# A change to a kernel

A Trainium2 kernel in Tile for eight cores. Each change is traced through the code before it is run; then its result is given, and at the end why.

## The inputs

From the reference program:

~~~python
kernel_name = 'mk_decoder_postln_d1_seqx_r8_08af9e'
~~~

The reference program's inputs, by name, type and shape, before any split over the cores:

~~~text
x: bfloat16 [2, 256, 512]
ctx_4096: bfloat16 [2, 512, 512]
L0_attn_A_log: bfloat16 [512, 16]
L0_attn_D: bfloat16 [512]
L0_attn_x_proj_w: bfloat16 [48, 512]
L0_attn_dt_proj_w: bfloat16 [512, 16]
L0_attn_dt_proj_b: bfloat16 [512]
L0_xattn_Wq: bfloat16 [512, 4096]
L0_xattn_Wk: bfloat16 [512, 1024]
L0_xattn_Wv: bfloat16 [512, 1024]
L0_xattn_Wo: bfloat16 [4096, 512]
L0_xattn_q_norm_w: bfloat16 [128]
L0_xattn_k_norm_w: bfloat16 [128]
L0_ffn_W_gate: bfloat16 [512, 8]
L0_ffn_b_gate: bfloat16 [8]
L0_ffn_W_e: bfloat16 [8, 512, 512]
L0_ffn_b_e: bfloat16 [8, 512]
~~~

## The kernel

This version passes the check below.

~~~python
from concourse import mybir
import concourse.bass as bass
BF = mybir.dt.bfloat16
FH = mybir.dt.float16
F32 = mybir.dt.float32
U32 = mybir.dt.uint32
I32 = mybir.dt.int32
ET = mybir.EngineType
ACT = mybir.ActivationFunctionType
ALU = mybir.AluOpType
RG = [list(range(8))]
def input_shard_spec():
    quad = ("core_b", "hbm")
    return {
        "x": ("core_a", None, None),
        "ctx_4096": ("core_a", None, None),
        "L0_attn_A_log": (quad, None),
        "L0_attn_D": (quad,),
        "L0_attn_dt_proj_w": (quad, None),
        "L0_attn_dt_proj_b": (quad,),
        "L0_xattn_Wq": (None, quad),
        "L0_xattn_Wk": (None, quad),
        "L0_xattn_Wv": (None, quad),
        "L0_xattn_Wo": (quad, None),
    }
BANK = 2048
LIMIT = 3600.0
class Pinned:
    def __init__(self, tc, engine):
        self.tc, self.engine, self.pinning, self.last = tc, engine, True, None
    def __getattr__(self, name):
        fn = getattr(self.engine, name)
        def call(*args, **kwargs):
            ins = fn(*args, **kwargs)
            if self.pinning:
                self.tc.keep_in_program_order(ins)
                if self.last is not None:
                    self.tc.add_manual_dep(
                        ins.ins, self.last.ins.name,
                        mybir.DependencyInfo(mybir.DependencyClass.NoSync, mybir.DependencyReason.DATA),
                        reason="program order")
                self.last = ins
            return ins
        return call
    def release(self):
        self.pinning, self.last = False, None
def kernel(tc, ins, outs):
    nc = tc.nc
    V, S, P, T, SY = (Pinned(tc, e) for e in (nc.vector, nc.scalar, nc.gpsimd, nc.tensor, nc.sync))
    with tc.sbuf_pool(name="cst", bufs=1) as cst, tc.sbuf_pool(name="wrk", bufs=2) as wrk, \
            tc.psum_pool(name="ps", bufs=1) as ps:
        def bank(name, first, n=1, shape=(128, 512), dt=F32):
            return ps.tile(list(shape), dt, name=name, tag="bank%d_%d" % (first, n), bufs=n, offset=first * BANK)
        def misc(name, shape=(128, 512), dt=F32):
            return bank(name, 6, 2, shape, dt)
        def sb(shape, dt, name, tag=None):
            return cst.tile(list(shape), dt, name=name, tag=tag or name, bufs=1)
        def flat(ap):
            return ap.rearrange("p a b -> p (a b)")
        def after(dma, ins_):
            tc.add_manual_dep(dma.ins, ins_.ins.name,
                              mybir.DependencyInfo(mybir.DependencyClass.Sync, mybir.DependencyReason.DATA),
                              reason="load order")
        nc.scalar.preload_act_table_set("natural_log_exp_and_others")
        x_sb = sb([128, 2, 512], BF, "x_sb")
        for t in range(2):
            SY.dma_start(out=x_sb[:, t], in_=ins["x"][0, t * 128:(t + 1) * 128, :])
        xpw = sb([48, 512], BF, "xpw")
        SY.dma_start(out=xpw[:], in_=ins["L0_attn_x_proj_w"][:, :])
        dtw = sb([128, 16], BF, "dtw")
        S.dma_start(out=dtw[:], in_=ins["L0_attn_dt_proj_w"][:, :])
        alog = sb([128, 16], BF, "alog")
        S.dma_start(out=alog[:], in_=ins["L0_attn_A_log"][:, :])
        dtb = sb([1, 128], BF, "dtb")
        S.dma_start(out=dtb[:], in_=ins["L0_attn_dt_proj_b"][:].unsqueeze(0))
        dvec = sb([128, 1], BF, "dvec")
        SY.dma_start(out=dvec[:], in_=ins["L0_attn_D"][:].unsqueeze(1))
        qnw = sb([128, 1], BF, "qnw")
        SY.dma_start(out=qnw[:], in_=ins["L0_xattn_q_norm_w"][:].unsqueeze(1))
        knw = sb([128, 1], BF, "knw")
        SY.dma_start(out=knw[:], in_=ins["L0_xattn_k_norm_w"][:].unsqueeze(1))
        ctx = sb([128, 4, 512], BF, "ctx")
        SY.dma_start(out=ctx[:], in_=ins["ctx_4096"][0].rearrange("(t p) d -> p t d", p=128))
        wk = sb([128, 4, 256], BF, "wk")
        SY.dma_start(out=wk[:], in_=ins["L0_xattn_Wk"].rearrange("(k p) c -> p k c", p=128))
        wv = sb([128, 4, 256], BF, "wv")
        SY.dma_start(out=wv[:], in_=ins["L0_xattn_Wv"].rearrange("(k p) c -> p k c", p=128))
        wq = sb([128, 4, 1024], BF, "wq")
        SY.dma_start(out=wq[:], in_=ins["L0_xattn_Wq"].rearrange("(k p) c -> p k c", p=128))
        wo = sb([128, 8, 512], BF, "wo")
        wg = sb([128, 4, 8], BF, "wg")
        bg = sb([1, 8], BF, "bg")
        be = sb([8, 512], BF, "be")
        we = sb([128, 8, 4, 512], BF, "we")
        def load_expert(e, dep=None):
            d = SY.dma_start(out=we[:, e], in_=ins["L0_ffn_W_e"][e].rearrange("(k p) h -> p k h", p=128))
            if dep is not None:
                after(d, dep)
        load_expert(0)
        load_expert(1)
        onesb = sb([128, 256], BF, "onesb")
        V.memset(onesb[:], 1.0)
        eps5 = sb([128, 1], F32, "eps5")
        V.memset(eps5[:], 1e-5)
        kep = sb([128, 1], F32, "kep")
        V.memset(kep[:], 128e-6)
        kel = sb([128, 1], F32, "kel")
        V.memset(kel[:], 128e-11)
        quart = sb([1, 128], BF, "quart")
        V.memset(quart[:], 0.25)
        qep = sb([4, 1], F32, "qep")
        V.memset(qep[:], 1e-11)
        ident = sb([128, 128], BF, "ident")
        P.memset(ident[:], 1.0)
        P.affine_select(out=ident[:], in_=ident[:], pattern=[[-1, 128]], compare_op=ALU.is_equal,
                        fill=0.0, base=0, channel_multiplier=1)
        e1 = sb([128, 128, 16], FH, "e1")
        for c in range(4):
            P.tensor_copy(e1[:, c * 32:(c + 1) * 32, :],
                          ident[:, c * 32:(c + 1) * 32].unsqueeze(2).to_broadcast([128, 32, 16]))
        da = [sb([128, 8, 130], F32, "da%d" % c) for c in range(2)]
        ub = [[sb([128, 8, 130], FH, "ub%d%d" % (hf, c)) for c in range(2)] for hf in range(2)]
        for c in range(2):
            P.memset(da[c][:, :, 0:2], 0.0)
            P.memset(ub[0][c][:, :, 0:2], 0.0)
            P.memset(ub[1][c][:, :, 0:1], 0.0)
        fold = sb([128, 256], FH, "fold")
        P.memset(fold[:], 1.0)
        P.affine_select(out=fold[:], in_=fold[:], pattern=[[-16, 256]], compare_op=ALU.is_ge,
                        fill=0.0, base=2048, channel_multiplier=1)
        P.affine_select(out=fold[:], in_=fold[:], pattern=[[16, 256]], compare_op=ALU.is_ge,
                        fill=0.0, base=15 - 2048, channel_multiplier=-1)
        def warm(n, first, cols=256):
            w_ps = bank("warm", first, 1, (128, cols))
            for _ in range(n):
                T.matmul(w_ps[:], lhsT=onesb[:, 0:128], rhs=onesb[:, 0:cols], start=True, stop=True)
        warm(8, 5)
        pid = nc.vector.partition_id()
        identh = sb([128, 128], FH, "identh")
        V.tensor_copy(identh[:], ident[:])
        amat = sb([128, 16], F32, "amat")
        S.activation(amat[:], alog[:], ACT.Exp)
        amh = sb([128, 16], FH, "amh")
        S.mul(amh[:], amat[:], -1.0)
        ea = sb([128, 128, 16], FH, "ea")
        def build_ea(eng, c):
            eng.tensor_tensor(ea[:, c * 32:(c + 1) * 32, :],
                              identh[:, c * 32:(c + 1) * 32].unsqueeze(2).to_broadcast([128, 32, 16]),
                              amh[:].unsqueeze(1).to_broadcast([128, 32, 16]), ALU.mult)
        xT_ps = bank("xT_ps", 0, 1, (128, 4, 256), BF)
        xT = sb([128, 4, 256], BF, "xT")
        def turn_x(t):
            for k in range(4):
                T.transpose(xT_ps[:, k, t * 128:(t + 1) * 128], x_sb[:, t, k * 128:(k + 1) * 128], ident[:])
        def take_x(t):
            V.tensor_copy(xT[:, :, t * 128:(t + 1) * 128], xT_ps[:, :, t * 128:(t + 1) * 128])
        dtwT_ps = bank("dtwT_ps", 2, 1, (16, 128), BF)
        dtwT = sb([16, 128], BF, "dtwT")
        w2_ps = bank("w2_ps", 3, 1, (128, 4, 128))
        w2 = sb([128, 4, 128], FH, "w2")
        wp_ps = misc("wp_ps", (128, 4, 48), BF)
        turn_x(0)
        T.transpose(dtwT_ps[:], dtw[:], ident[:])
        S.copy(dtwT[:], dtwT_ps[:])
        turn_x(1)
        take_x(0)
        for k in range(4):
            T.matmul(w2_ps[:, k, :], lhsT=xpw[0:16, k * 128:(k + 1) * 128], rhs=dtwT[:], start=True, stop=True)
        S.copy(w2[:], w2_ps[:])
        take_x(1)
        for k in range(4):
            T.transpose(wp_ps[:, k, :], xpw[:, k * 128:(k + 1) * 128], ident[0:48, 0:48])
        wB = sb([128, 4, 8, 16], BF, "wB")
        wC = sb([128, 4, 8, 16], BF, "wC")
        V.tensor_copy(wB[:], wp_ps[:, :, 16:32].unsqueeze(2).to_broadcast([128, 4, 8, 16]))
        z_ps = bank("z_ps", 5, 1, (128, 256))
        for k in range(4):
            T.matmul(z_ps[:], lhsT=w2[:, k, :], rhs=xT[:, k, :], start=k == 0, stop=False)
        T.matmul(z_ps[:], lhsT=dtb[:], rhs=onesb[0:1, :], start=False, stop=True)
        xo = sb([128, 256], BF, "xo")
        V.tensor_copy(xo[:], xT[:, bass.ds(pid % 4, 1), :].rearrange("p a f -> p (a f)"))
        build_ea(V, 0)
        build_ea(V, 1)
        V.tensor_copy(wC[:], wp_ps[:, :, 32:48].unsqueeze(2).to_broadcast([128, 4, 8, 16]))
        za = sb([128, 256], F32, "za")
        dt = sb([128, 256], FH, "dt")
        u = sb([128, 256], FH, "u")
        def steps(hf):
            r = slice(hf * 128, hf * 128 + 128)
            S.activation(za[:, r], z_ps[:, r], ACT.Abs)
            S.activation(za[:, r], za[:, r], ACT.Exp, scale=-1.0)
            S.activation(za[:, r], za[:, r], ACT.Ln, bias=1.0)
        def steps_v(hf):
            r = slice(hf * 128, hf * 128 + 128)
            V.scalar_tensor_tensor(dt[:, r], z_ps[:, r], 0.0, za[:, r], ALU.max, ALU.add)
            V.tensor_tensor(u[:, r], dt[:, r], xo[:, r], ALU.mult)
        bc_ps = bank("bc_ps", 4, 1, (128, 2, 256))
        def project_bc(i, w):
            for k in range(4):
                T.matmul(bc_ps[:, i, :], lhsT=w[:, k].rearrange("p a b -> p (a b)"), rhs=xT[:, k, :],
                         start=k == 0, stop=k == 3)
        bcs = sb([128, 2, 256], FH, "bcs")
        steps(0)
        project_bc(0, wB)
        project_bc(1, wC)
        steps_v(0)
        S.copy(bcs[:, 0], bc_ps[:, 0])
        steps(1)
        tsl = [slice(hf * 128, hf * 128 + 128) for hf in range(2)]
        da_ps, ub_ps, us, h, hc, y_ps = {}, {}, {}, {}, {}, {}
        def mm_da(hf, c):
            da_ps[hf, c] = ps.tile([128, 1024], F32, name="da_ps", tag="da", bufs=1, offset=0)
            for q in range(8):
                g = c * 8 + q
                T.matmul(da_ps[hf, c][:, q * 128:(q + 1) * 128], lhsT=flat(ea[:, g * 8:(g + 1) * 8, :]),
                         rhs=dt[:, tsl[hf]], start=True, stop=True)
        def mm_ub(hf, c):
            ub_ps[hf, c] = ps.tile([128, 1024], F32, name="ub_ps", tag="ub", bufs=1, offset=2 * BANK)
            for q in range(8):
                g = c * 8 + q
                T.matmul(ub_ps[hf, c][:, q * 128:(q + 1) * 128], lhsT=flat(e1[:, g * 8:(g + 1) * 8, :]),
                         rhs=u[:, tsl[hf]], start=True, stop=True)
        def decay(hf, c):
            S.activation(da[c][:, :, 2:130], da_ps[hf, c][:].rearrange("p (a b) -> p a b", a=8), ACT.Exp)
        def us_copy(hf, c):
            us[hf, c] = wrk.tile([128, 8, 128], FH, name="us")
            S.copy(flat(us[hf, c][:]), ub_ps[hf, c][:])
        def drive(eng, hf, c, direct=False):
            if hf:
                eng.tensor_copy(ub[hf][c][:, :, 1:2], h[0, c][:, :, 129:130])
            src = ub_ps[hf, c][:].rearrange("p (a b) -> p a b", a=8) if direct else us[hf, c][:]
            eng.tensor_tensor(ub[hf][c][:, :, 2:130], src,
                              bcs[:, 0:1, tsl[hf]].to_broadcast([128, 8, 128]), ALU.mult)
        def scan(hf, c):
            h[hf, c] = sb([128, 8, 130], FH, "h%d%d" % (hf, c))
            V.tensor_tensor_scan(flat(h[hf, c][:]), flat(da[c][:]), flat(ub[hf][c][:]), 0.0, ALU.mult, ALU.add)
        def read(eng, hf, c):
            hc[hf, c] = wrk.tile([128, 8, 128], FH, name="hc")
            eng.tensor_tensor(hc[hf, c][:], h[hf, c][:, :, 2:130],
                              bcs[:, 1:2, tsl[hf]].to_broadcast([128, 8, 128]), ALU.mult)
        def mm_y(hf, c):
            if c == 0:
                y_ps[hf] = bank("y_ps", 4, 1, (128, 128))
            for q in range(8):
                g = c * 8 + q
                T.matmul(y_ps[hf][:], lhsT=fold[:, 128 - g * 8:256 - g * 8], rhs=hc[hf, c][:, q, :],
                         start=g == 0, stop=g == 15)
        d1 = sb([128, 1], F32, "d1")
        sg = [sb([128, 8, 128], FH, "sg%d" % hf) for hf in range(2)]
        def exchange1(hf):
            s_own = sb([128, 128], FH, "s_own%d" % hf)
            V.scalar_tensor_tensor(s_own[:], xo[:, tsl[hf]], d1[:], y_ps[hf][:], ALU.mult, ALU.add)
            with tc.collective(replica_groups=RG, shared_outs=[sg[hf][:]], sems=1) as cc:
                (recv,) = cc.sems
                cc.remote_dma_broadcast_einops(sg[hf][:], s_own[:], remote_sem=recv, repeat="R p f -> S p R f")
                cc.wait_inc(recv, 16, acquire=[sg[hf][:]])
        cT = sb([128, 4, 512], BF, "cT")
        cT_ps = {}
        def mm_cT(k):
            cT_ps[k] = misc("cT_ps", (128, 512), BF)
            for t in range(4):
                T.transpose(cT_ps[k][:, t * 128:(t + 1) * 128], ctx[:, t, k * 128:(k + 1) * 128], ident[:])
        def cp_cT(k):
            S.copy(cT[:, k, :], cT_ps[k][:])
        kT = sb([128, 2, 768], FH, "kT")
        ksq = sb([128, 2, 768], BF, "ksq")
        vv = sb([128, 6, 2, 129], BF, "vv")
        rk = sb([128, 6, 2], F32, "rk")
        wqk = sb([128, 1], F32, "wqk")
        gate = sb([128, 1], F32, "gate")
        for c in (2, 3):
            build_ea(P, c)
        P.tensor_tensor(wqk[:], qnw[:], knw[:], ALU.mult)
        wsq = sb([128, 1], F32, "wsq")
        P.tensor_tensor(wsq[:], wqk[:], wqk[:], ALU.mult)
        identf = sb([128, 128], F32, "identf")
        P.tensor_copy(identf[:], ident[:])
        wb = sb([128, 128], F32, "wb")
        P.tensor_copy(wb[:], wsq[:].to_broadcast([128, 128]))
        zrow = sb([1, 258], BF, "zrow")
        P.memset(zrow[:], 0.0)
        mch = sb([128, 1], FH, "mch")
        P.memset(mch[:], 1.0 / 512)
        mcb = sb([128, 1], BF, "mcb")
        P.memset(mcb[:], 1.0 / 512)
        mean1 = sb([128, 128], FH, "mean1")
        P.memset(mean1[:], 1.0 / 512)
        mean1b = sb([128, 128], BF, "mean1b")
        P.memset(mean1b[:], 1.0 / 512)
        qcol = sb([128, 7], BF, "qcol")
        P.memset(qcol[:], 0.0)
        P.memset(qcol[:, 3:4], 1.0 / 128)
        qrow = sb([4, 4, 128], FH, "qrow")
        P.memset(qrow[:], 1.0)
        P.affine_select(out=qrow[:], in_=qrow[:], pattern=[[-1, 4], [0, 128]], compare_op=ALU.is_equal,
                        fill=0.0, base=0, channel_multiplier=1)
        erow = sb([8, 4, 2, 64], BF, "erow")
        P.memset(erow[:], 1.0)
        P.affine_select(out=erow[:], in_=erow[:], pattern=[[-2, 4], [-1, 2], [0, 64]], compare_op=ALU.is_equal,
                        fill=0.0, base=0, channel_multiplier=1)
        sel = sb([128, 2, 2, 2, 16], FH, "sel")
        P.memset(sel[:], 0.0)
        idv = identh[:].rearrange("p (b r t) -> p b r t", b=2, r=4)
        selv = sb([128, 2, 16], FH, "selv")
        P.tensor_add(selv[:], idv[:, :, 0], idv[:, :, 1])
        P.tensor_add(selv[:], selv[:], idv[:, :, 2])
        for hh in range(2):
            P.tensor_add(sel[:, hh, :, hh, :], selv[:], idv[:, :, 3])
        stk = sb([128, 64], FH, "stk")
        P.tensor_add(stk[:], identh[:, 0:64], identh[:, 64:128])
        iota = sb([128, 8], F32, "iota")
        for e in range(8):
            P.memset(iota[:, e:e + 1], float(e))
        for j in range(2):
            P.memset(vv[:, :, j, 128:129], 1.0)
        def warmer(n):
            warm(n, 5)
        def scale_keys(i0, i1, r, bias):
            ks = misc("ks_ps", (128, i1 - i0, 2))
            for i in range(i0, i1):
                for j in range(2):
                    T.matmul(ks[:, i - i0, j:j + 1], lhsT=ksq[:, j, i * 128:(i + 1) * 128],
                             rhs=qcol[:, 3:4], start=True, stop=True)
            S.activation(r[:], ks[:], ACT.Ln, scale=128.0, bias=bias)
            S.activation(rk[:, i0:i1], r[:], ACT.Exp, scale=-0.5, bias=gate[:])
        s4, ssq, xc, vr = {}, {}, {}, {}
        def arrive(hf):
            s4[hf] = sb([128, 4, 128], FH, "s4_%d" % hf)
            cp = V.tensor_copy(s4[hf][:], sg[hf][:, bass.ds((pid // 4) * 4, 4), :])
            return cp
        sm = {}
        def small(name, shape, off):
            if not sm:
                sm[0] = bank("sm_ps", 4)
            return sm[0][0:shape[0], off // 4:off // 4 + shape[1]]
        def mm_mean(hf):
            mu_ps = small("mu_ps", (128, 128), 1024) if hf else misc("mu_ps", (128, 128))
            for k in range(4):
                T.matmul(mu_ps[:], lhsT=mean1[:], rhs=s4[hf][:, k, :], start=k == 0, stop=k == 3)
            mu = wrk.tile([128, 128], FH, name="mu")
            S.copy(mu[:], mu_ps[:])
            return mu
        def centre(hf, mu):
            xc[hf] = sb([128, 4, 128], FH, "xc%d" % hf)
            V.tensor_tensor(xc[hf][:], s4[hf][:], mu[:].unsqueeze(1).to_broadcast([128, 4, 128]), ALU.subtract)
            ssq[hf] = wrk.tile([128, 4, 128], BF, name="ssq")
        def mm_k(j):
            k_ps = misc("k_ps")
            for k in range(4):
                T.matmul(k_ps[:], lhsT=wk[:, k, j * 128:(j + 1) * 128], rhs=cT[:, k, :], start=k == 0, stop=k == 3)
            S.copy(kT[:, j, 0:512], k_ps[:])
        v_ps = {}
        def mm_v(t):
            v_ps[t] = bank("v_ps", 2 + t % 2, 1, (128, 2, 128))
            for k in range(4):
                T.matmul(flat(v_ps[t][:]), lhsT=cT[:, k, t * 128:(t + 1) * 128], rhs=wv[:, k, :],
                         start=k == 0, stop=k == 3)
            S.copy(vv[:, t, :, 0:128], v_ps[t][:])
        mm_ub(0, 0)
        mm_da(0, 0)
        decay(0, 0)
        S.copy(bcs[:, 1], bc_ps[:, 1])
        unsafe = sb([1, 1], I32, "unsafe")
        wm_ps = misc("wm_ps", (128, 128))
        T.matmul(wm_ps[:], lhsT=wb[:], rhs=identf[:], start=True, stop=True)
        wm = sb([128, 1], F32, "wm")
        drive(V, 0, 0, direct=True)
        steps_v(1)
        scan(0, 0)
        mm_ub(0, 1)
        mm_da(0, 1)
        us_copy(0, 1)
        decay(0, 1)
        mm_cT(0)
        mm_ub(1, 0)
        read(P, 0, 0)
        drive(V, 0, 1)
        us_copy(1, 0)
        mm_da(1, 0)
        cp_cT(0)
        scan(0, 1)
        drive(P, 1, 0)
        mm_ub(1, 1)
        us_copy(1, 1)
        decay(1, 0)
        mm_y(0, 0)
        read(V, 0, 1)
        mm_y(0, 1)
        drive(V, 1, 1)
        V.tensor_scalar_add(d1[:], dvec[:], 1.0)
        V.reduce_max(wm[:], wm_ps[:], axis=mybir.AxisListType.X)
        exchange1(0)
        mm_cT(1)
        mm_da(1, 1)
        decay(1, 1)
        cp_cT(1)
        mm_cT(2)
        cp_cT(2)
        mm_cT(3)
        cp_cT(3)
        scan(1, 0)
        read(P, 1, 0)
        mm_k(0)
        cp0 = arrive(0)
        mu0 = mm_mean(0)
        mm_k(1)
        P.tensor_tensor(ksq[:, 0, 0:512], kT[:, 0, 0:512], kT[:, 0, 0:512], ALU.mult)
        P.tensor_tensor(ksq[:, 1, 0:512], kT[:, 1, 0:512], kT[:, 1, 0:512], ALU.mult)
        scan(1, 1)
        mm_y(1, 0)
        centre(0, mu0)
        d = SY.dma_start(out=wo[:], in_=ins["L0_xattn_Wo"].rearrange("(h p) c -> p h c", p=128))
        after(d, cp0)
        load_expert(2)
        qh = sb([128, 2, 2, 4, 128], FH, "qh")
        q_ps, qs, qsq, var_ps = {}, {}, {}, {}
        def mm_q(hf, j, heads=range(4)):
            if heads[0] == 0:
                q_ps[j] = misc("q_ps", (128, 4, 128))
            for hh in heads:
                for k in range(4):
                    T.matmul(q_ps[j][:, hh, :], lhsT=wq[:, k, (4 * j + hh) * 128:(4 * j + hh + 1) * 128],
                             rhs=xc[hf][:, k, :], start=k == 0, stop=k == 3)
        def mm_var(hf):
            ps_ = small("var_ps", (128, 256), 0)
            for k in range(4):
                T.matmul(ps_[0:1, 0:128], lhsT=mcb[:], rhs=ssq[hf][:, k, :], start=k == 0, stop=k == 3)
            for k in range(4):
                T.matmul(ps_[:, 128:129], lhsT=ssq[hf][:, k, :], rhs=mcb[:], start=k == 0, stop=k == 3)
            var_ps[hf] = ps_
        def take_var(hf):
            vr[hf] = sb([1, 128], BF, "vr%d" % hf)
            V.tensor_scalar_mul(vr[hf][:], var_ps[hf][0:1, 0:128], 1e-6)
            ke = sb([128, 1], F32, "ke%d" % hf)
            V.tensor_scalar(ke[:], var_ps[hf][:, 128:129], 128e-6, 128e-11, ALU.mult, ALU.add)
            return ke
        def latent_rs(hf, ke):
            rs = sb([128, 1], F32, "rs%d" % hf)
            S.activation(rs[:], ke[:], ACT.Ln, scale=1 / 128e-6)
            S.activation(rs[:], rs[:], ACT.Exp, scale=-0.5)
            return rs
        def square_q(j):
            qsq[j] = wrk.tile([128, 4, 128], BF, name="qsq")
            S.activation(qsq[j][:], q_ps[j][:], ACT.Square)
        def take_q(j):
            qs[j] = wrk.tile([128, 4, 128], FH, name="qs")
            V.tensor_scalar_mul(qs[j][:], q_ps[j][:], wqk[:])
        rq = {}
        def mm_qn(hf, j, where=None):
            qn_ps = where or misc("qn_ps", (4, 128))
            for hh in range(4):
                T.matmul(qn_ps[:], lhsT=qcol[:, 3 - hh:7 - hh], rhs=qsq[j][:, hh, :], start=hh == 0, stop=False)
            T.matmul(qn_ps[:], lhsT=onesb[0:1, 0:4], rhs=vr[hf][:], start=False, stop=True)
            qn = wrk.tile([4, 128], F32, name="qn")
            S.activation(qn[:], qn_ps[:], ACT.Ln, bias=qep[:])
            rq[j] = wrk.tile([4, 128], FH, name="rq")
            S.activation(rq[j][:], qn[:], ACT.Exp, scale=-0.5)
        def norm_q(hf, j, where=None):
            rq_ps = where or misc("rq_ps", (128, 4, 128))
            for hh in range(4):
                T.matmul(rq_ps[:, hh, :], lhsT=qrow[:, hh, :], rhs=rq[j][:], start=True, stop=True)
            V.tensor_tensor(qh[:, hf, j], qs[j][:], rq_ps[:], ALU.mult)
        def latent_k(hf):
            off = 512 + hf * 128
            k_ps = misc("kl_ps", (128, 2, 128))
            for j in range(2):
                for k in range(4):
                    T.matmul(k_ps[:, j, :], lhsT=wk[:, k, j * 128:(j + 1) * 128], rhs=xc[hf][:, k, :],
                             start=k == 0, stop=k == 3)
            V.tensor_copy(kT[:, :, off:off + 128], k_ps[:])
            V.tensor_tensor(ksq[:, :, off:off + 128], kT[:, :, off:off + 128], kT[:, :, off:off + 128], ALU.mult)
        def latent_v(hf, rs):
            vl_ps = misc("vl_ps", (128, 2, 128))
            for k in range(4):
                T.matmul(flat(vl_ps[:]), lhsT=xc[hf][:, k, :], rhs=wv[:, k, :], start=k == 0, stop=k == 3)
            V.tensor_scalar_mul(vv[:, 4 + hf, :, 0:128], vl_ps[:], rs[:])
        def latent_scale(hf, ke):
            rl = wrk.tile([128, 1, 2], F32, name="rl")
            scale_keys(4 + hf, 5 + hf, rl, ke[:])
        oT = sb([128, 2, 8, 128], FH, "oT")
        o_ps, pts = {}, {}
        def mm_s(hf, j, i):
            s_ps = bank("s_ps", 0, 2)
            T.matmul(s_ps[:], lhsT=kT[:, j, i * 128:(i + 1) * 128],
                     rhs=qh[:, hf, j].rearrange("p a b -> p (a b)"), start=True, stop=True)
            pt = wrk.tile([128, 4, 128], BF, name="pt", bufs=4)
            S.activation(flat(pt[:]), s_ps[:], ACT.Exp, scale=rk[:, i, j:j + 1])
            pts[hf, j, i] = pt
        def mm_o(hf, j, i):
            if i == 0:
                o_ps[hf, j] = ps.tile([128, 2, 512], F32, name="o_ps", tag="o%d" % j, bufs=1,
                                      offset=(2 + 2 * j) * BANK)
                for a in range(2):
                    T.matmul(o_ps[hf, j][:, a, 0:258], lhsT=zrow[:, 0:128], rhs=zrow[:], start=True, stop=False)
            for hh in range(4):
                o = o_ps[hf, j][:, hh // 2, (hh % 2) * 129:(hh % 2) * 129 + 129]
                T.matmul(o, lhsT=pts[hf, j, i][:, hh, :], rhs=vv[:, i, j, :], start=False, stop=i == 5 and hh % 2 == 1)
        def attend(seq):
            prev = None
            for cur in seq:
                mm_s(*cur)
                if prev is not None:
                    mm_o(*prev)
                prev = cur
            return prev
        on = {}
        def normalise(hf, j):
            o = o_ps[hf, j][:, :, 0:258].rearrange("p a (b c) -> p a b c", b=2)
            rd = wrk.tile([128, 2, 2, 1], F32, name="rd")
            V.reciprocal(rd[:], o[:, :, :, 128:129])
            on[hf, j] = wrk.tile([128, 2, 2, 128], FH, name="on")
            for a in range(2):
                V.tensor_tensor(on[hf, j][:, a], o[:, a, :, 0:128], rd[:, a].to_broadcast([128, 2, 128]), ALU.mult)
        def turn(hf, j):
            t_ps = misc("oT_ps", (128, 4, 128), FH)
            for hh in range(4):
                T.transpose(t_ps[:, hh, :], on[hf, j][:, hh // 2, hh % 2, :], identh[:])
            V.tensor_copy(oT[:, hf, 4 * j:4 * j + 4, :], t_ps[:])
        part = sb([128, 2, 512], FH, "part")
        w_ps = {}
        def project(hf, j, heads=range(4)):
            if j == 0 and heads[0] == 0:
                w_ps[hf] = misc("w_ps")
            for hq in (4 * j + hh for hh in heads):
                T.matmul(w_ps[hf][:], lhsT=oT[:, hf, hq, :], rhs=wo[:, hq, :], start=hq == 0, stop=hq == 7)
        S.activation(ssq[0][:], xc[0][:], ACT.Square)
        read(V, 1, 1)
        mm_q(0, 0, range(0, 2))
        mm_y(1, 1)
        V.tensor_scalar(gate[:], wm[:], LIMIT / 128, -1e4, ALU.is_gt, ALU.mult)
        V.tensor_scalar(unsafe[:], wm[0:1, :], LIMIT / 128, None, ALU.is_gt)
        exchange1(1)
        mm_q(0, 0, range(2, 4))
        square_q(0)
        mm_var(0)
        mm_q(0, 1)
        ke0 = take_var(0)
        take_q(0)
        square_q(1)
        mm_qn(0, 0, small("qn_ps", (4, 128), 1536))
        mm_v(0)
        cp1 = arrive(1)
        for e in range(3, 8):
            load_expert(e, cp1 if e == 3 else None)
        SY.dma_start(out=wg[:], in_=ins["L0_ffn_W_gate"].rearrange("(k p) e -> p k e", p=128))
        SY.dma_start(out=bg[:], in_=ins["L0_ffn_b_gate"][:].unsqueeze(0))
        SY.dma_start(out=be[:], in_=ins["L0_ffn_b_e"][:, :])
        rt = sb([128, 4, 2], F32, "rt")
        scale_keys(0, 4, rt, kep[:])
        uns = nc.values_load(unsafe[:], min_val=0, max_val=1)
        mu1 = mm_mean(1)
        take_q(1)
        norm_q(0, 0, bank("rq0_ps", 5, 1, (128, 4, 128)))
        mm_v(1)
        mm_qn(0, 1, small("qn_ps", (4, 128), 1536))
        centre(1, mu1)
        mm_q(1, 0, range(0, 2))
        mm_s(0, 0, 0)
        mm_v(2)
        V.tensor_tensor(ssq[1][:], xc[1][:], xc[1][:], ALU.mult)
        norm_q(0, 1, bank("rq1_ps", 5, 1, (128, 4, 128)))
        mm_q(1, 0, range(2, 4))
        square_q(0)
        mm_s(0, 0, 1)
        mm_v(3)
        mm_var(1)
        mm_o(0, 0, 0)
        take_q(0)
        ke1 = take_var(1)
        mm_q(1, 1, range(0, 2))
        mm_s(0, 0, 2)
        mm_o(0, 0, 1)
        mm_qn(1, 0, small("qn_ps", (4, 128), 1536))
        mm_q(1, 1, range(2, 4))
        square_q(1)
        mm_s(0, 0, 3)
        mm_o(0, 0, 2)
        take_q(1)
        mm_s(0, 1, 0)
        mm_o(0, 0, 3)
        norm_q(1, 0)
        mm_qn(1, 1, small("qn_ps", (4, 128), 1536))
        mm_s(0, 1, 1)
        mm_o(0, 1, 0)
        rs0 = latent_rs(0, ke0)
        latent_k(0)
        mm_s(0, 1, 2)
        mm_o(0, 1, 1)
        norm_q(1, 1)
        latent_v(0, rs0)
        rs1 = latent_rs(1, ke1)
        mm_s(0, 1, 3)
        mm_o(0, 1, 2)
        latent_k(1)
        latent_scale(0, ke0)
        mm_s(0, 0, 4)
        mm_o(0, 1, 3)
        latent_v(1, rs1)
        mm_s(0, 1, 4)
        mm_o(0, 0, 4)
        latent_scale(1, ke1)
        first, second = range(0, 2), range(2, 4)
        mm_s(0, 0, 5)
        mm_o(0, 1, 4)
        mm_s(0, 1, 5)
        mm_o(0, 0, 5)
        mm_s(1, 0, 0)
        normalise(0, 0)
        mm_o(0, 1, 5)
        mm_s(1, 0, 1)
        turn(0, 0)
        normalise(0, 1)
        mm_o(1, 0, 0)
        mm_s(1, 0, 2)
        mm_o(1, 0, 1)
        turn(0, 1)
        mm_s(1, 0, 3)
        project(0, 0, first)
        mm_o(1, 0, 2)
        mm_s(1, 0, 4)
        project(0, 0, second)
        mm_o(1, 0, 3)
        mm_s(1, 0, 5)
        project(0, 1, first)
        mm_o(1, 0, 4)
        mm_s(1, 1, 0)
        project(0, 1, second)
        mm_o(1, 0, 5)
        V.tensor_copy(part[:, 0, :], w_ps[0][:])
        normalise(1, 0)
        own = sb([128, 4, 2, 2, 16], FH, "own")
        for hf in range(2):
            V.tensor_copy(own[:, :, :, hf, :],
                          sg[hf][:].rearrange("p (b k) t -> p k b t", b=2)[:, :, :, bass.ds(pid * 16, 16)])
        mm_s(1, 1, 1)
        mm_o(1, 1, 0)
        turn(1, 0)
        mm_s(1, 1, 2)
        mm_o(1, 1, 1)
        def layer_norm(src, out, name, pieces=1, between=None):
            st = sb([64, 6], F32, "st_" + name)
            V.bn_stats(st[:], src[:])
            mv = sb([64, 2], F32, "mv_" + name)
            V.bn_aggr(mv[:], st[:])
            if between is not None:
                between()
            r = sb([64, 1], F32, "r_" + name)
            S.activation(r[:], mv[:, 1:2], ACT.Ln, bias=eps5[0:64, :])
            S.activation(r[:], r[:], ACT.Exp, scale=-0.5)
            n = 512 // pieces
            for i in range(pieces):
                V.tensor_scalar(out[:, i * n:(i + 1) * n], src[:, i * n:(i + 1) * n], mv[:, 0:1], r[:],
                                ALU.subtract, ALU.mult)
        xr_ps = misc("xr_ps", (64, 512), FH)
        for k in range(4):
            T.transpose(xr_ps[:, k * 128:(k + 1) * 128], own[:, k].rearrange("p a b c -> p (a b c)"), identh[:])
        xr = sb([64, 512], FH, "xr")
        def between():
            mm_s(1, 1, 3)
            mm_o(1, 1, 2)
            mm_s(1, 1, 4)
        layer_norm(xr_ps, xr, "r", 1, between)
        w_ps[1] = misc("wa_ps", (128, 256))
        w_b = bank("wb_ps", 2, 1, (128, 256))
        def project_half(heads, j):
            for c, w in enumerate((w_ps[1], w_b)):
                for hq in (4 * j + hh for hh in heads):
                    T.matmul(w[:], lhsT=oT[:, 1, hq, :], rhs=wo[:, hq, c * 256:(c + 1) * 256],
                             start=hq == 0, stop=hq == 7)
        project_half(first, 0)
        mm_o(1, 1, 3)
        mm_s(1, 1, 5)
        project_half(second, 0)
        mm_o(1, 1, 4)
        mm_o(1, 1, 5)
        o11 = o_ps[1, 1][:, :, 0:258].rearrange("p a (b c) -> p a b c", b=2)
        rd11 = sb([128, 2, 2, 1], F32, "rd11")
        V.reciprocal(rd11[:], o11[:, :, :, 128:129])
        on11 = sb([128, 2, 2, 128], FH, "on11")
        t11 = misc("oT_ps", (128, 4, 128), FH)
        for a in range(2):
            V.tensor_tensor(on11[:, a], o11[:, a, :, 0:128], rd11[:, a].to_broadcast([128, 2, 128]), ALU.mult)
            for b in range(2):
                T.transpose(t11[:, 2 * a + b, :], on11[:, a, b, :], identh[:])
            S.copy(oT[:, 1, 4 + 2 * a:6 + 2 * a, :], t11[:, 2 * a:2 * a + 2, :])
            project_half((first, second)[a], 1)
        S.copy(part[:, 1, 0:256], w_ps[1][:])
        V.tensor_copy(part[:, 1, 256:512], w_b[:])
        for e in (V, S, T, P, SY):
            e.release()
        with tc.If(uns > 0):
            kh = sb([128, 2, 768], FH, "kh", "da1")
            for j in range(2):
                rkb = sb([128, 768], F32, "rkb%d" % j, "ea")
                for a, b in ((0, 512), (512, 768)):
                    kk_ps = misc("kk_ps")
                    T.matmul(kk_ps[:, 0:b - a], lhsT=mean1b[:], rhs=ksq[:, j, a:b], start=True, stop=a == 0)
                    if a:
                        for hf in range(2):
                            T.matmul(kk_ps[:, hf * 128:hf * 128 + 128], lhsT=quart[:], rhs=vr[hf][:],
                                     start=False, stop=True)
                    S.activation(rkb[:, a:b], kk_ps[:, 0:b - a], ACT.Ln, scale=512.0, bias=kel[:] if a else kep[:])
                S.activation(rkb[:], rkb[:], ACT.Exp, scale=-0.5)
                V.tensor_tensor(kh[:, j, :], kT[:, j, :], rkb[:], ALU.mult)
            qflat = qh[:].rearrange("p a b c t -> p (a b c) t")
            oflat = oT[:].rearrange("p a b t -> p (a b) t")
            with tc.For_i(0, 16, 1) as it:
                kv = (it // 4) % 2
                f_ps = ps.tile([128, 1024], F32, name="fs_ps", tag="da", bufs=1, offset=0)
                for a, b in ((0, 512), (512, 768)):
                    T.matmul(f_ps[:, a:b], lhsT=flat(qflat[:, bass.ds(it, 1), :]),
                             rhs=flat(kh[:, bass.ds(kv, 1), a:b]), start=True, stop=True)
                nm = sb([128, 1], F32, "nm")
                V.reduce_max(nm[:], f_ps[:, 0:768], axis=mybir.AxisListType.X, negate=True)
                pq = sb([128, 768], F32, "pq", "e1")
                dn = sb([128, 1], F32, "dn")
                S.activation(pq[:], f_ps[:, 0:768], ACT.Exp, bias=nm[:], accum_out=dn[:])
                V.reciprocal(dn[:], dn[:])
                pb = sb([128, 768], BF, "pb", "x_sb")
                V.tensor_scalar_mul(pb[:], pq[:], dn[:])
                pT_ps = misc("pT_ps", (128, 768), BF)
                for i in range(6):
                    T.transpose(pT_ps[:, i * 128:(i + 1) * 128], pb[:, i * 128:(i + 1) * 128], ident[:])
                pT = sb([128, 768], BF, "pT", "da0")
                V.tensor_copy(pT[:], pT_ps[:])
                fo_ps = misc("fo_ps", (128, 128))
                for i in range(6):
                    T.matmul(fo_ps[:], lhsT=vv[:, i, bass.ds(kv, 1), 0:128].rearrange("p a b -> p (a b)"),
                             rhs=pT[:, i * 128:(i + 1) * 128], start=i == 0, stop=i == 5)
                V.tensor_copy(flat(oflat[:, bass.ds(it, 1), :]), fo_ps[:])
            for hf in range(2):
                for j in range(2):
                    project(hf, j)
                V.tensor_copy(part[:, hf, :], w_ps[hf][:])
        for e in (V, S, T, P, SY):
            e.pinning = True
        rec = sb([128, 2, 512], FH, "rec")
        with tc.collective(replica_groups=RG, shared_outs=[rec[:]], sems=1) as cc:
            (recv,) = cc.sems
            cc.remote_dma_broadcast_einops(rec[:], part[:], remote_sem=recv, rearrange="R (S t) h f -> S (R t) h f")
            cc.wait_inc(recv, 16, acquire=[rec[:]])
        t_ps = bank("t_ps", 5, 1, (64, 512))
        for t in range(2):
            T.matmul(t_ps[:], lhsT=sel[:, t].rearrange("p a b c -> p (a b c)"), rhs=rec[:, t, :],
                     start=t == 0, stop=False)
        T.matmul(t_ps[:], lhsT=identh[0:64, 0:64], rhs=xr[:], start=False, stop=True)
        x2 = sb([64, 512], FH, "x2")
        layer_norm(t_ps, x2, "a", 2)
        f_ps = [bank("f_ps%d" % j, j) for j in range(4)]
        for j in range(4):
            T.matmul(f_ps[j][:], lhsT=erow[:, j].rearrange("p a b -> p (a b)"), rhs=be[:], start=True, stop=False)
        warm(4, 4)
        x2T_ps = misc("x2T_ps", (128, 4, 64), FH)
        for k in range(4):
            T.transpose(x2T_ps[:, k, :], x2[:, k * 128:(k + 1) * 128], identh[0:64, 0:64])
        x2T = sb([128, 4, 2, 64], FH, "x2T")
        V.tensor_copy(x2T[:], x2T_ps[:].unsqueeze(2).to_broadcast([128, 4, 2, 64]))
        lg_ps = misc("lg_ps", (128, 8))
        for k in range(4):
            T.matmul(lg_ps[:], lhsT=flat(x2T[:, k]), rhs=wg[:, k, :], start=k == 0, stop=False)
        T.matmul(lg_ps[:], lhsT=onesb[0:1, 0:128], rhs=bg[:], start=False, stop=True)
        lg = sb([128, 8], F32, "lg")
        V.tensor_copy(lg[:], lg_ps[:])
        top = sb([128, 8], F32, "top")
        ti = sb([128, 8], U32, "ti")
        V.max(top[:], lg[:])
        V.max_index(ti[:], top[:], lg[:])
        tf = sb([128, 2], F32, "tf")
        V.tensor_copy(tf[:], ti[:, 0:2])
        m1 = sb([128, 8], F32, "m1")
        V.tensor_scalar(m1[:], iota[:], tf[:, 0:1], 0.5, ALU.is_equal, ALU.mult)
        m2 = sb([128, 8], F32, "m2")
        V.tensor_scalar(m2[:], iota[:], tf[:, 1:2], 0.5, ALU.is_equal, ALU.mult)
        mj = sb([128, 4], F32, "mj")
        for c in range(2):
            r = slice(64 * c, 64 * c + 64)
            V.tensor_tensor(mj[r, :], m1[r, c:8:2], m2[r, c:8:2], ALU.add)
        fa = sb([128, 4, 512], FH, "fa")
        r_ps = bank("r_ps", 5, 1, (64, 512))
        for j in range(4):
            for k in range(4):
                for c in range(2):
                    T.matmul(f_ps[j][64 * c:64 * c + 64, :], lhsT=x2T[:, k, c, :], rhs=we[:, 2 * j + c, k, :],
                             start=False, stop=k == 3)
            if j == 3:
                V.tensor_scalar(fa[:, j, 0:256], f_ps[j][:, 0:256], 0.0, mj[:, j:j + 1], ALU.max, ALU.mult)
                S.activation(fa[:, j, 256:512], f_ps[j][:, 256:512], ACT.Relu, scale=mj[:, j:j + 1])
            elif j == 1:
                V.tensor_scalar(fa[:, j, :], f_ps[j][:], 0.0, mj[:, j:j + 1], ALU.max, ALU.mult)
            else:
                S.activation(fa[:, j, :], f_ps[j][:], ACT.Relu, scale=mj[:, j:j + 1])
        T.matmul(r_ps[:], lhsT=identh[0:64, 0:64], rhs=x2[:], start=True, stop=False)
        for j in range(4):
            T.matmul(r_ps[:], lhsT=stk[:], rhs=fa[:, j, :], start=False, stop=j == 3)
        o = sb([64, 512], BF, "o")
        layer_norm(r_ps, o, "b")
        gat = sb([128, 4, 512], BF, "gat")
        with tc.collective(replica_groups=RG, shared_outs=[gat[:]], sems=1) as cc:
            (recv,) = cc.sems
            cc.remote_dma_broadcast_einops(gat[:], o[:], remote_sem=recv, repeat="R (h t) f -> S (R t) h f",
                                           sizes={"h": 4})
            cc.wait_inc(recv, 16, acquire=[gat[:]])
        SY.dma_start(out=outs[0].rearrange("b (h p) d -> p (b h) d", p=128), in_=gat[:])
~~~

## The check

Each version is built for the chip and then run in the instruction-level simulator with its race detector on. The run must end, and the outputs must be finite and agree with the reference within bounds. A version can fail by a data race, a semaphore race, a deadlock, NaN or inf, wrong values, a read of memory that it has not written, or a refusal by the build. The simulator fills memory that was never written with NaN and refuses most reads of bytes that still belong to an earlier tile. Tile gives a tile its slot at its first write; tiles of one tag take their slots in the order in which the code first writes them, while other ready work may be reordered; a deadlock over slots is found when the kernel is built. The race detector takes semaphore waits and drains, with what follows from them, as order. Queue order serves between TensorE's matmuls and transposes, except in the row-tile case below; on another engine it does not order a compute instruction's write after an earlier compute instruction's read, whatever the distance. It also counts as data races, when nothing orders them, two engines on one PSUM bank and 32-partition quadrant, reads included; two matmuls from different row tiles of one tiling mode into one bank and quadrant; and two Pool instructions in which different Q7 cores both read or both write the same 16 partitions, the cores being counted from each operand's start partition. A wait on an engine's compute instruction covers its earlier compute instructions. Most reads of SBUF or PSUM bytes last written under another tensor's name are refused, padding included.

## Change 1, to the kernel above

~~~diff
--- before.py
+++ after.py
@@ -240,7 +240,7 @@
                               bcs[:, 1:2, tsl[hf]].to_broadcast([128, 8, 128]), ALU.mult)
         def mm_y(hf, c):
             if c == 0:
-                y_ps[hf] = bank("y_ps", 4, 1, (128, 128))
+                y_ps[hf] = bank("y_ps", 1 if hf else 4, 1, (128, 128))
             for q in range(8):
                 g = c * 8 + q
                 T.matmul(y_ps[hf][:], lhsT=fold[:, 128 - g * 8:256 - g * 8], rhs=hc[hf, c][:, q, :],
@@ -340,9 +340,9 @@
             mu = wrk.tile([128, 128], FH, name="mu")
             S.copy(mu[:], mu_ps[:])
             return mu
-        def centre(hf, mu):
+        def centre(hf, mu, eng=V):
             xc[hf] = sb([128, 4, 128], FH, "xc%d" % hf)
-            V.tensor_tensor(xc[hf][:], s4[hf][:], mu[:].unsqueeze(1).to_broadcast([128, 4, 128]), ALU.subtract)
+            eng.tensor_tensor(xc[hf][:], s4[hf][:], mu[:].unsqueeze(1).to_broadcast([128, 4, 128]), ALU.subtract)
             ssq[hf] = wrk.tile([128, 4, 128], BF, name="ssq")
         def mm_k(j):
             k_ps = misc("k_ps")
@@ -361,8 +361,6 @@
         decay(0, 0)
         S.copy(bcs[:, 1], bc_ps[:, 1])
         unsafe = sb([1, 1], I32, "unsafe")
-        wm_ps = misc("wm_ps", (128, 128))
-        T.matmul(wm_ps[:], lhsT=wb[:], rhs=identf[:], start=True, stop=True)
         wm = sb([128, 1], F32, "wm")
         drive(V, 0, 0, direct=True)
         steps_v(1)
@@ -372,6 +370,8 @@
         us_copy(0, 1)
         decay(0, 1)
         mm_cT(0)
+        wm_ps = bank("wm_ps", 5, 1, (128, 128))
+        T.matmul(wm_ps[:], lhsT=wb[:], rhs=identf[:], start=True, stop=True)
         mm_ub(1, 0)
         read(P, 0, 0)
         drive(V, 0, 1)
@@ -380,35 +380,39 @@
         cp_cT(0)
         scan(0, 1)
         drive(P, 1, 0)
+        mm_cT(1)
         mm_ub(1, 1)
         us_copy(1, 1)
         decay(1, 0)
+        mm_cT(2)
+        cp_cT(1)
         mm_y(0, 0)
+        cp_cT(2)
         read(V, 0, 1)
+        mm_cT(3)
+        cp_cT(3)
         mm_y(0, 1)
         drive(V, 1, 1)
         V.tensor_scalar_add(d1[:], dvec[:], 1.0)
         V.reduce_max(wm[:], wm_ps[:], axis=mybir.AxisListType.X)
         exchange1(0)
-        mm_cT(1)
         mm_da(1, 1)
         decay(1, 1)
-        cp_cT(1)
-        mm_cT(2)
-        cp_cT(2)
-        mm_cT(3)
-        cp_cT(3)
+        mm_k(0)
+        mm_k(1)
         scan(1, 0)
-        read(P, 1, 0)
-        mm_k(0)
+        P.tensor_tensor(ksq[:, 0, 0:512], kT[:, 0, 0:512], kT[:, 0, 0:512], ALU.mult)
+        mm_v(0)
+        mm_v(1)
         cp0 = arrive(0)
         mu0 = mm_mean(0)
-        mm_k(1)
-        P.tensor_tensor(ksq[:, 0, 0:512], kT[:, 0, 0:512], kT[:, 0, 0:512], ALU.mult)
+        mm_v(2)
+        mm_v(3)
+        centre(0, mu0, P)
+        S.activation(ssq[0][:], xc[0][:], ACT.Square)
         P.tensor_tensor(ksq[:, 1, 0:512], kT[:, 1, 0:512], kT[:, 1, 0:512], ALU.mult)
         scan(1, 1)
-        mm_y(1, 0)
-        centre(0, mu0)
+        read(V, 1, 0)
         d = SY.dma_start(out=wo[:], in_=ins["L0_xattn_Wo"].rearrange("(h p) c -> p h c", p=128))
         after(d, cp0)
         load_expert(2)
@@ -442,9 +446,12 @@
         def square_q(j):
             qsq[j] = wrk.tile([128, 4, 128], BF, name="qsq")
             S.activation(qsq[j][:], q_ps[j][:], ACT.Square)
-        def take_q(j):
+        def take_q(j, on_act=False):
             qs[j] = wrk.tile([128, 4, 128], FH, name="qs")
-            V.tensor_scalar_mul(qs[j][:], q_ps[j][:], wqk[:])
+            if on_act:
+                S.mul(qs[j][:], q_ps[j][:], wqk[:])
+            else:
+                V.tensor_scalar_mul(qs[j][:], q_ps[j][:], wqk[:])
         rq = {}
         def mm_qn(hf, j, where=None):
             qn_ps = where or misc("qn_ps", (4, 128))
@@ -523,53 +530,47 @@
                 w_ps[hf] = misc("w_ps")
             for hq in (4 * j + hh for hh in heads):
                 T.matmul(w_ps[hf][:], lhsT=oT[:, hf, hq, :], rhs=wo[:, hq, :], start=hq == 0, stop=hq == 7)
-        S.activation(ssq[0][:], xc[0][:], ACT.Square)
         read(V, 1, 1)
-        mm_q(0, 0, range(0, 2))
+        mm_q(0, 0)
+        square_q(0)
+        take_q(0, True)
+        mm_var(0)
+        mm_y(1, 0)
         mm_y(1, 1)
         V.tensor_scalar(gate[:], wm[:], LIMIT / 128, -1e4, ALU.is_gt, ALU.mult)
         V.tensor_scalar(unsafe[:], wm[0:1, :], LIMIT / 128, None, ALU.is_gt)
+        ke0 = take_var(0)
         exchange1(1)
-        mm_q(0, 0, range(2, 4))
-        square_q(0)
-        mm_var(0)
+        mm_qn(0, 0, small("qn_ps", (4, 128), 1536))
         mm_q(0, 1)
-        ke0 = take_var(0)
-        take_q(0)
         square_q(1)
-        mm_qn(0, 0, small("qn_ps", (4, 128), 1536))
-        mm_v(0)
+        take_q(1, True)
+        norm_q(0, 0, bank("rq0_ps", 5, 1, (128, 4, 128)))
+        rt = sb([128, 4, 2], F32, "rt")
+        scale_keys(0, 4, rt, kep[:])
+        mm_qn(0, 1, small("qn_ps", (4, 128), 1536))
+        uns = nc.values_load(unsafe[:], min_val=0, max_val=1)
+        norm_q(0, 1, bank("rq1_ps", 5, 1, (128, 4, 128)))
+        mm_s(0, 0, 0)
         cp1 = arrive(1)
         for e in range(3, 8):
             load_expert(e, cp1 if e == 3 else None)
         SY.dma_start(out=wg[:], in_=ins["L0_ffn_W_gate"].rearrange("(k p) e -> p k e", p=128))
         SY.dma_start(out=bg[:], in_=ins["L0_ffn_b_gate"][:].unsqueeze(0))
         SY.dma_start(out=be[:], in_=ins["L0_ffn_b_e"][:, :])
-        rt = sb([128, 4, 2], F32, "rt")
-        scale_keys(0, 4, rt, kep[:])
-        uns = nc.values_load(unsafe[:], min_val=0, max_val=1)
         mu1 = mm_mean(1)
-        take_q(1)
-        norm_q(0, 0, bank("rq0_ps", 5, 1, (128, 4, 128)))
-        mm_v(1)
-        mm_qn(0, 1, small("qn_ps", (4, 128), 1536))
+        mm_s(0, 0, 1)
+        mm_o(0, 0, 0)
         centre(1, mu1)
-        mm_q(1, 0, range(0, 2))
-        mm_s(0, 0, 0)
-        mm_v(2)
         V.tensor_tensor(ssq[1][:], xc[1][:], xc[1][:], ALU.mult)
-        norm_q(0, 1, bank("rq1_ps", 5, 1, (128, 4, 128)))
-        mm_q(1, 0, range(2, 4))
+        mm_q(1, 0)
         square_q(0)
-        mm_s(0, 0, 1)
-        mm_v(3)
+        mm_s(0, 0, 2)
+        mm_o(0, 0, 1)
         mm_var(1)
-        mm_o(0, 0, 0)
         take_q(0)
         ke1 = take_var(1)
         mm_q(1, 1, range(0, 2))
-        mm_s(0, 0, 2)
-        mm_o(0, 0, 1)
         mm_qn(1, 0, small("qn_ps", (4, 128), 1536))
         mm_q(1, 1, range(2, 4))
         square_q(1)
@@ -698,7 +699,7 @@
                     if a:
                         for hf in range(2):
                             T.matmul(kk_ps[:, hf * 128:hf * 128 + 128], lhsT=quart[:], rhs=vr[hf][:],
-                                     start=False, stop=True)
+                                     start=False, stop=hf == 1)
                     S.activation(rkb[:, a:b], kk_ps[:, 0:b - a], ACT.Ln, scale=512.0, bias=kel[:] if a else kep[:])
                 S.activation(rkb[:], rkb[:], ACT.Exp, scale=-0.5)
                 V.tensor_tensor(kh[:, j, :], kT[:, j, :], rkb[:], ALU.mult)
@@ -739,6 +740,7 @@
             (recv,) = cc.sems
             cc.remote_dma_broadcast_einops(rec[:], part[:], remote_sem=recv, rearrange="R (S t) h f -> S (R t) h f")
             cc.wait_inc(recv, 16, acquire=[rec[:]])
+        warm(9, 4)
         t_ps = bank("t_ps", 5, 1, (64, 512))
         for t in range(2):
             T.matmul(t_ps[:], lhsT=sel[:, t].rearrange("p a b c -> p (a b c)"), rhs=rec[:, t, :],
@@ -749,7 +751,7 @@
         f_ps = [bank("f_ps%d" % j, j) for j in range(4)]
         for j in range(4):
             T.matmul(f_ps[j][:], lhsT=erow[:, j].rearrange("p a b -> p (a b)"), rhs=be[:], start=True, stop=False)
-        warm(4, 4)
+        warm(8, 4)
         x2T_ps = misc("x2T_ps", (128, 4, 64), FH)
         for k in range(4):
             T.transpose(x2T_ps[:, k, :], x2[:, k * 128:(k + 1) * 128], identh[0:64, 0:64])
~~~

### Trace

1. The hunks in diff order:
 - `y_ps[1]` moves from bank 4 to bank 1 (tag `bank1_1`, offset 2048).
 - `centre` takes an engine; half 0 uses Pool.
 - `wm_ps` moves from the misc ring (banks 6, 7) to bank 5, after `mm_cT(0)`.
 - `mm_cT(1..3)`, `mm_k`, `mm_v(0..3)`, the `ksq` row 0 product and the `ssq[0]` square move earlier; `read(1, 0)` goes to V after `scan(1, 1)`, and `mm_y(1, 0)` moves later.
 - `take_q` gains a ScalarE form.
 - The half 0 query work, `scale_keys`, `arrive(1)` and the first `mm_s`/`mm_o` calls are reordered.
 - In the `If` block `stop=True` becomes `stop=hf == 1`.
 - `warm(9, 4)` is added and `warm(4, 4)` becomes `warm(8, 4)`.

2. Bank 1. Does `y_ps[1]` meet a live tile? The `da` tile covers banks 0 and 1; its last use before the `If` is `mm_da(1, 1)`, read by `decay(1, 1)`. That ACTIVATE precedes the copies feeding `mm_q(0, 0)`, and `mm_y(1, 0)` follows on T. The next owner is `s_ps` (`bank0_2`): `mm_s(0, 0, 0)` takes bank 0 and `mm_s(0, 0, 1)` bank 1. `exchange1(1)` reads `y_ps[1]` into `s_own` on V before either call, and V needs nothing from those scores first. `f_ps[1]` shares tag `bank1_1` much later. The tiles follow one another.

3. Bank 4. `small` creates one tile, now first written by `mm_var(0)`. The earlier owner `y_ps[0]` is read by `exchange1(0)`. Byte ranges: var 0–1023, mu 1024–1535, qn 1536–2047. With `y_ps[1]` still here, `mm_var(0)` before `mm_y(1, 0)` would have crossed it; bank 1 removes that. Do start flags in the shared bank spoil data? The Trainium skill's PSUM page says `first_mm` clears the bits and not the data. Each group here runs to its end before the next begins: two var groups, qn, qn, mu, then var again. Reads by V and S are of the same tile, so Tile orders them against T. The last small use is `mm_qn(1, 1)`, still ahead of `mm_o(0, 1, 0)`, which claims banks 4 and 5.

4. Bank 5. Order: warm, `z_ps`, `wm_ps`, `rq0_ps`, `rq1_ps`, then `o_ps` j=1. The `wm_ps` matmul waits for `steps(1)` on S and `steps_v(1)` on V. V runs `drive(V, 0, 0)` first, needing `mm_ub(0, 0)` and `bcs`, both ahead of this matmul on T and S. `wb` and `identf` are written on P before `read(P, 0, 0)` and need no T result of later date. `reduce_max` reads `wm_ps` before `exchange1(0)`, so `rq0_ps` finds the bank free.

5. Misc ring, two slots: wp, cT0, cT1, cT2, cT3, k0, k1, mu0, q0, q1, ks, q0', q1'. The waits on the tile two earlier, from cT2 on, are:
 - cT2 waits for `cp_cT(0)`, which S runs before `us_copy(1, 1)`.
 - cT3 waits for `cp_cT(1)`, which follows `decay(1, 0)`; its `mm_da(1, 0)` is earlier on T.
 - k0 and k1 wait for `cp_cT(2)` and `cp_cT(3)`.
 - mu0 and q0 wait for the k copies, q1 for the mu copy.
 - ks waits for `square_q(0)` and `take_q(0, True)`, both issued on S before the ks Ln.
 - q0' waits for `square_q(1)` and `take_q(1, True)`; q1' waits for the ks Ln.
 
 Each wait points backwards in the engine's order, so no cycle forms.

6. Banks 2 and 3. `mm_v(0)` follows `mm_ub(1, 1)`, whose reader `us_copy(1, 1)` is earlier on S. `mm_v(2)` waits for the first v copy. `mm_v(3)` is copied before the `Square`, and `mm_o(0, 0, 0)` claims `o_ps` afterwards. Every key tile `vv[:, 0..3]` is therefore written before the first attend.

7. SBUF rings. `hc` has two slots: `read(V, 1, 0)` reuses that of (0, 0), consumed by `mm_y(0, 0)`; `read(V, 1, 1)` reuses (0, 1). Both matmul groups are earlier on T. `qs[0]` of half 1 needs `norm_q(0, 0)`, earlier on V. `qsq[0]` of half 1 needs `mm_qn(0, 0)`, earlier on T. `pt` has four slots, with at most three ahead.

8. Pool centring. `s4`, `mu` and `xc` lie in SBUF, so Pool touches no PSUM. `mu0` is copied by S after `mm_mean(0)`, which needs `arrive(0)` on V after `scan(1, 0)`. Could this hold up an exchange it needs? `exchange1(0)` is issued before it on every core. `exchange1(1)` comes later and nothing in `centre(0)` needs it. All Pool operands start at partition 0, so each core keeps its own 16 partitions. `ksq` row 1 follows on P and is read only by `scale_keys`.

9. Across V and T: V does `scan(1, 1)`, the two reads, the gates, `take_var(0)`, `s_own`. T does `mm_q(0, 0)`, `mm_var(0)`, `mm_y(1, 0)`, `mm_y(1, 1)`. `mm_var(0)` needs `ssq[0]` from S and `xc[0]` from P, neither of which waits for those V reads. `scan(1, 1)` needs `decay(1, 1)`, earlier on S. The two queues advance together.

10. `S.mul(qs[j][:], q_ps[j][:], wqk[:])`: does the engine accept a per-partition factor? The Trainium skill's ScalarE page gives scale as an immediate or a [128, 1] pointer operand, reading PSUM is allowed, and `wqk` is fp32 [128, 1] written on P. The printed kernel only shows `S.mul` with a number, so the wrapper's acceptance is a small doubt; the arithmetic equals the V form.

11. Scores: `rk` is written by `scale_keys` before the first `mm_s` exp on S; `gate` comes from V before `take_var(0)`. `uns` is loaded after `unsafe` is written. Listed in order, `mm_s` and `mm_o` for (0, 0) run 0, 1, o0, 2, o1, 3, o2: none lost or doubled.

12. The stop flag: the half 0 columns no longer carry a stop. The PSUM page gives `last_mm` no observable effect, and `mm_o` likewise stops only on odd heads before its bank is read. Sums are unchanged.

13. `warm(9, 4)`: `onesb` has all 256 columns set. Bank 4's previous owner `o_ps[1, 1]` is read by the reciprocal and the products before `part` is filled, and Tile orders the reuse. Nothing reads the result.

14. The riskiest new access is `y_ps[1]` in bank 1 between `da` and `s_ps`; `decay(1, 1)` before and the `s_own` read after it close that. The only residue is the wrapper question of step 10. The forecast is that the version passes.

Verdict before the run: it passes the check (chance of passing: 86 in 100).

### Result

The version passed the check.

## Why change 1 passed

A near version deadlocked:

~~~text
concourse.bass_interp.DeadlockException: Deadlock detected!
Tile y_ps_559 (needed by I-560, InstMatmult from kernel.py::34) is waiting for a slot of tag 'bank4_1' of pool 'ps' (bufs=1); all of that tag's slots are held by sm_ps_550.
If the tiles on a line above must be live at the same time, raise bufs= for their tag or give some of them another tag.
If tiles on the same bytes must be live at the same time, give one of them other bytes, for example with offset= or a larger ring window.
Core 0, ins I-561, InstMatmult from kernel.py::34 deadlocked waiting for instruction I-560, InstMatmult from kernel.py::34 to start in instruction I-561
[cut]
~~~

From that version to this one:

~~~diff
--- before.py
+++ after.py
@@ -241,5 +241,5 @@
         def mm_y(hf, c):
             if c == 0:
-                y_ps[hf] = bank("y_ps", 4, 1, (128, 128))
+                y_ps[hf] = bank("y_ps", 1 if hf else 4, 1, (128, 128))
             for q in range(8):
                 g = c * 8 + q
~~~

The change computes `mm_var(0)` before `mm_y(1, 0)`. `mm_var(0)` calls `small`, whose single tile `sm_ps` takes the only slot of tag `bank4_1` and stays in use: mean 1, both `mm_qn` results of each half and `mm_var(1)` are written into it much later. With `y_ps[1]` in bank 4, as in the near version, its first matmul needs that slot. The message says so: `y_ps_559` waits for `bank4_1`, all slots "held by sm_ps_550". The slot could be freed only after accesses that come later on the same queues. `mm_mean(1)`, for instance, reads `s4[1]`, which comes from `exchange1(1)`, which needs `y_ps[1]` itself.

The line that prevents this is `y_ps[hf] = bank("y_ps", 1 if hf else 4, 1, (128, 128))`. Bank 1 is free then: the last `da` tile before the `If` block is read by `decay(1, 1)`, which stands before the copies feeding `mm_q(0, 0)`, and `s_ps` claims bank 1 only at `mm_s(0, 0, 1)`, after `exchange1(1)` has read `y_ps[1]` on the Vector queue. In the kernel before the change, bank 4 served both because `mm_y(1, 1)` and `exchange1(1)` stood before `mm_var(0)`. The deciding rule, one slot per first write in code order, comes from the check's text and the message; the near version gave no program.

On a chip. No chip run of this version is shown, and a pass in the simulator leaves that open.

The trace in hindsight. Step 3 decided it: "With `y_ps[1]` still here, `mm_var(0)` before `mm_y(1, 0)` would have crossed it; bank 1 removes that." The near version's message confirms this, and step 2 gives the order in bank 1.

Two statements are false. Step 3 says "The last small use is `mm_qn(1, 1)`, still ahead of `mm_o(0, 1, 0)`": that order holds, but its list "two var groups, qn, qn, mu, then var again" stops short; two more `mm_qn` groups, (1, 0) and (1, 1), follow. They also run one after another, so the conclusion stands. Step 8 says that `ksq` row 1 "is read only by `scale_keys`"; the `If` block reads it too, through `rhs=ksq[:, j, a:b]`. That read comes long after the Pool write, so nothing else in the step changes.

The pass settles step 10's doubt: `S.mul` accepts the [128, 1] operand `wqk`.

To carry over. When a long-lived tile in a one-slot bank is first written earlier than before, check every other tile of that tag that is now first written after it, and whether the long-lived tile's later uses come behind that first write on the same queue or depend on that tile's result.
